# Interleaving of side work in the two feed-forward stages (tensor, vector and Pool programs), with a semaphore declaration dropped in agent attention

A Trainium2 kernel in raw Bass, reviewed for correctness before it was run.

## The reference

~~~python
import numpy as np
import jax
import jax.numpy as jnp
def _softmax(x, axis=-1):
    return jax.nn.softmax(x, axis=axis)
def _gelu(x):
    return jax.nn.gelu(x, approximate=True)
def _silu(x):
    return jax.nn.silu(x)
def _sigmoid(x):
    return jax.nn.sigmoid(x)
def _layernorm(x, axis=-1, eps=1e-05):
    m = jnp.mean(x, axis=axis, keepdims=True)
    v = jnp.var(x, axis=axis, keepdims=True)
    return (x - m) / jnp.sqrt(v + eps)
def _scatter_add(tgt, idx, src, axis=0):
    return tgt.at[idx].add(src)
def _segment_sum(src, seg, n):
    return jax.ops.segment_sum(src, seg, n)
kernel_name = 'mk_adaln_d2_jaxref_r4_48ee40'
def setup_inputs(seed: int=0):
    np.random.seed(seed)
    _w = jnp.asarray
    def _L0_attn_setup():
        import jax, jax.numpy as jnp
        import numpy as np
        B, N, C = (8, 1024, 256)
        key = jax.random.key(seed)
        k1, k2, k3 = jax.random.split(key, 3)
        x = jax.random.normal(k1, (B, N, C), dtype=jnp.float32)
        w_qkv = jax.random.normal(k2, (3 * C, C), dtype=jnp.float32) * C ** (-0.5)
        w_conv1 = jax.random.normal(k3, (C,), dtype=jnp.float32) * C ** (-0.5)
        return {'x': x, 'w_qkv': w_qkv, 'w_conv1': w_conv1}
    _L0_attn_in = _L0_attn_setup()
    def _L0_ffn_setup():
        import jax, jax.numpy as jnp
        import numpy as np
        CAP_FACTOR = 1.5
        key = jax.random.key(seed)
        ks = jax.random.split(key, 6)
        E, S, D, M = (48, 4, 256, 256)
        K = D // S
        x = jax.random.normal(ks[0], (4, 1024, D), dtype=jnp.float32)
        Wr = jax.random.normal(ks[1], (E, D), dtype=jnp.float32) * 0.02
        W1 = jax.random.normal(ks[2], (E, S, D, M), dtype=jnp.float32) * (1.0 / np.sqrt(D))
        b1 = jnp.zeros((E, S, M), dtype=jnp.float32)
        W2 = jax.random.normal(ks[3], (E, S, M, K), dtype=jnp.float32) * (1.0 / np.sqrt(M))
        b2 = jnp.zeros((E, S, K), dtype=jnp.float32)
        return {'x': x, 'Wr': Wr, 'W1': W1, 'b1': b1, 'W2': W2, 'b2': b2}
    _L0_ffn_in = _L0_ffn_setup()
    _L0_c = _w((lambda *s: np.random.randn(*s).astype(np.float32) * 0.05)(4, 256))
    _L0_wmod = _w((lambda *s: np.random.randn(*s).astype(np.float32) * 0.05)(256, 6 * 256) * 256 ** (-0.5))
    def _L1_attn_setup():
        import jax, jax.numpy as jnp
        import numpy as np
        B, N, D = (4, 1024, 256)
        H, DH = (16, 64)
        DFF = 1024
        M = 64
        EPS_KERN = 1e-06
        EPS_LN = 1e-06
        def _softmax_kernel_feats(data, proj, is_query):
            dn = 1.0 / jnp.sqrt(jnp.sqrt(jnp.float32(data.shape[-1])))
            ratio = 1.0 / jnp.sqrt(jnp.float32(proj.shape[0]))
            data_dash = jnp.einsum('bnhd,md->bnhm', data * dn, proj)
            diag = jnp.sum(jnp.square(data), axis=-1, keepdims=True) * (dn * dn) / 2.0
            if is_query:
                mx = jnp.max(data_dash, axis=-1, keepdims=True)
            else:
                mx = jnp.max(data_dash)
            return ratio * (jnp.exp(data_dash - diag - mx) + EPS_KERN)
        def _layernorm(x, g, b):
            mu = jnp.mean(x, axis=-1, keepdims=True)
            var = jnp.mean(jnp.square(x - mu), axis=-1, keepdims=True)
            return (x - mu) * jax.lax.rsqrt(var + EPS_LN) * g + b
        def _encoder_forward(x, Wq, Wk, Wv, Wo, proj, W1, b1, W2, b2, ln1_g, ln1_b, ln2_g, ln2_b):
            q = jnp.einsum('bnd,dhk->bnhk', x, Wq)
            k = jnp.einsum('bnd,dhk->bnhk', x, Wk)
            v = jnp.einsum('bnd,dhk->bnhk', x, Wv)
            qf = _softmax_kernel_feats(q, proj, True)
            kf = _softmax_kernel_feats(k, proj, False)
            kv = jnp.einsum('bnhm,bnhd->bhmd', kf, v)
            num = jnp.einsum('bnhm,bhmd->bnhd', qf, kv)
            den = jnp.einsum('bnhm,bhm->bnh', qf, jnp.sum(kf, axis=1))
            attn = num / den[..., None]
            attn_out = jnp.einsum('bnhd,hdo->bno', attn, Wo)
            out1 = _layernorm(x + attn_out, ln1_g, ln1_b)
            h = jax.nn.elu(out1 @ W1 + b1)
            ffn_out = h @ W2 + b2
            return _layernorm(out1 + ffn_out, ln2_g, ln2_b)
        key = jax.random.key(seed)
        ks = jax.random.split(key, 12)
        s = 0.02
        inp = {'x': jax.random.normal(ks[0], (B, N, D), jnp.float32), 'Wq': jax.random.normal(ks[1], (D, H, DH), jnp.float32) * s, 'Wk': jax.random.normal(ks[2], (D, H, DH), jnp.float32) * s, 'Wv': jax.random.normal(ks[3], (D, H, DH), jnp.float32) * s, 'Wo': jax.random.normal(ks[4], (H, DH, D), jnp.float32) * s, 'proj': jax.random.normal(ks[5], (M, DH), jnp.float32), 'W1': jax.random.normal(ks[6], (D, DFF), jnp.float32) * s, 'b1': jnp.zeros((DFF,), jnp.float32), 'W2': jax.random.normal(ks[7], (DFF, D), jnp.float32) * s, 'b2': jnp.zeros((D,), jnp.float32), 'ln1_g': jnp.ones((D,), jnp.float32), 'ln1_b': jnp.zeros((D,), jnp.float32), 'ln2_g': jnp.ones((D,), jnp.float32), 'ln2_b': jnp.zeros((D,), jnp.float32)}
        return inp
    _L1_attn_in = _L1_attn_setup()
    def _L1_ffn_setup():
        import jax, jax.numpy as jnp
        import numpy as np
        B, S, D_MODEL, D_FF = (4, 512, 256, 1024)
        def _quantum_transform(hidden, theta, w_real, w_imag):
            imag = w_imag * jnp.sin(theta + hidden * 0.1)
            quantum_phase = jnp.cos(theta) * w_real + jnp.sin(theta) * w_imag
            return hidden + quantum_phase * imag * 0.1
        key = jax.random.key(seed)
        ks = jax.random.split(key, 8)
        return {'x': jax.random.normal(ks[0], (B, S, D_MODEL), dtype=jnp.float32), 'W1': jax.random.normal(ks[1], (D_MODEL, D_FF), dtype=jnp.float32) * (1.0 / np.sqrt(D_MODEL)), 'b1': jnp.zeros((D_FF,), dtype=jnp.float32), 'quantum_phases': jax.random.normal(ks[2], (D_FF,), dtype=jnp.float32) * (2.0 * np.pi), 'quantum_weights_real': jax.random.normal(ks[3], (D_FF,), dtype=jnp.float32) * 0.1, 'quantum_weights_imag': jax.random.normal(ks[4], (D_FF,), dtype=jnp.float32) * 0.1, 'W2': jax.random.normal(ks[5], (D_FF, D_MODEL), dtype=jnp.float32) * (1.0 / np.sqrt(D_FF)), 'b2': jnp.zeros((D_MODEL,), dtype=jnp.float32)}
    _L1_ffn_in = _L1_ffn_setup()
    _L1_c = _w((lambda *s: np.random.randn(*s).astype(np.float32) * 0.05)(4, 256))
    _L1_wmod = _w((lambda *s: np.random.randn(*s).astype(np.float32) * 0.05)(256, 6 * 256) * 256 ** (-0.5))
    _d = {'L0_attn_x': _L0_attn_in['x'], 'L0_attn_w_qkv': _L0_attn_in['w_qkv'], 'L0_attn_w_conv1': _L0_attn_in['w_conv1'], 'L0_ffn_Wr': _L0_ffn_in['Wr'], 'L0_ffn_W1': _L0_ffn_in['W1'], 'L0_ffn_b1': _L0_ffn_in['b1'], 'L0_ffn_W2': _L0_ffn_in['W2'], 'L0_ffn_b2': _L0_ffn_in['b2'], 'L0_c': _L0_c, 'L0_wmod': _L0_wmod, 'L1_attn_Wq': _L1_attn_in['Wq'], 'L1_attn_Wk': _L1_attn_in['Wk'], 'L1_attn_Wv': _L1_attn_in['Wv'], 'L1_attn_Wo': _L1_attn_in['Wo'], 'L1_attn_proj': _L1_attn_in['proj'], 'L1_attn_W1': _L1_attn_in['W1'], 'L1_attn_b1': _L1_attn_in['b1'], 'L1_attn_W2': _L1_attn_in['W2'], 'L1_attn_b2': _L1_attn_in['b2'], 'L1_attn_ln1_g': _L1_attn_in['ln1_g'], 'L1_attn_ln1_b': _L1_attn_in['ln1_b'], 'L1_attn_ln2_g': _L1_attn_in['ln2_g'], 'L1_attn_ln2_b': _L1_attn_in['ln2_b'], 'L1_ffn_W1': _L1_ffn_in['W1'], 'L1_ffn_b1': _L1_ffn_in['b1'], 'L1_ffn_quantum_phases': _L1_ffn_in['quantum_phases'], 'L1_ffn_quantum_weights_real': _L1_ffn_in['quantum_weights_real'], 'L1_ffn_quantum_weights_imag': _L1_ffn_in['quantum_weights_imag'], 'L1_ffn_W2': _L1_ffn_in['W2'], 'L1_ffn_b2': _L1_ffn_in['b2'], 'L1_c': _L1_c, 'L1_wmod': _L1_wmod}
    _x0 = _d['L0_attn_x']
    _d['L0_attn_x'] = jax.random.normal(jax.random.fold_in(jax.random.key(seed), 1), (4, 1024, 256), dtype=_x0.dtype)
    del _x0
    return _d
def reference(L0_attn_x, L0_attn_w_qkv, L0_attn_w_conv1, L0_ffn_Wr, L0_ffn_W1, L0_ffn_b1, L0_ffn_W2, L0_ffn_b2, L0_c, L0_wmod, L1_attn_Wq, L1_attn_Wk, L1_attn_Wv, L1_attn_Wo, L1_attn_proj, L1_attn_W1, L1_attn_b1, L1_attn_W2, L1_attn_b2, L1_attn_ln1_g, L1_attn_ln1_b, L1_attn_ln2_g, L1_attn_ln2_b, L1_ffn_W1, L1_ffn_b1, L1_ffn_quantum_phases, L1_ffn_quantum_weights_real, L1_ffn_quantum_weights_imag, L1_ffn_W2, L1_ffn_b2, L1_c, L1_wmod):
    def _L0_attn_ref(x, w_qkv, w_conv1):
        import jax, jax.numpy as jnp
        import numpy as np
        B, N, C = (8, 1024, 256)
        b, n, c = x.shape
        scale = c ** (-0.5)
        qkv = jnp.einsum('bnc,dc->bnd', x, w_qkv)
        q = qkv[..., :c]
        k = qkv[..., c:2 * c]
        v = qkv[..., 2 * c:]
        agent = jnp.einsum('bnc,c->bn', q, w_conv1)
        agent_attn = jax.nn.softmax(jnp.einsum('bn,bnc->bc', agent * scale, k), axis=-1)
        agent_v = jax.nn.softmax(jnp.einsum('bc,bnc->bn', agent_attn, v), axis=-1)
        agent_v = jnp.einsum('bn,bnc->bc', agent_v, v)
        agent_tok = jax.nn.softmax(agent[:, :, None], axis=-1)
        return agent_tok * agent_v[:, None, :]
    def _L0_ffn_ref(x, Wr, W1, b1, W2, b2):
        import jax, jax.numpy as jnp
        import numpy as np
        CAP_FACTOR = 1.5
        orig_shape = x.shape
        D = x.shape[-1]
        E = Wr.shape[0]
        xf = x.reshape(-1, D)
        T = xf.shape[0]
        cap = int(CAP_FACTOR * T / E)
        logits = xf @ Wr.T
        vals, idx = jax.lax.top_k(logits.T, cap)
        w = jax.nn.softmax(vals, axis=-1)
        xg = xf[idx]
        h = jax.nn.gelu(jnp.einsum('ecd,esdm->ecsm', xg, W1) + b1[:, None], approximate=False)
        y = jnp.einsum('ecsm,esmk->ecsk', h, W2) + b2[:, None]
        y = y.reshape(E, cap, D) * w[..., None]
        out = jnp.zeros_like(xf).at[idx.reshape(-1)].add(y.reshape(-1, D))
        return out.reshape(orig_shape)
    def _L1_attn_ref(x, Wq, Wk, Wv, Wo, proj, W1, b1, W2, b2, ln1_g, ln1_b, ln2_g, ln2_b):
        import jax, jax.numpy as jnp
        import numpy as np
        B, N, D = (4, 1024, 256)
        H, DH = (16, 64)
        DFF = 1024
        M = 64
        EPS_KERN = 1e-06
        EPS_LN = 1e-06
        def _softmax_kernel_feats(data, proj, is_query):
            dn = 1.0 / jnp.sqrt(jnp.sqrt(jnp.float32(data.shape[-1])))
            ratio = 1.0 / jnp.sqrt(jnp.float32(proj.shape[0]))
            data_dash = jnp.einsum('bnhd,md->bnhm', data * dn, proj)
            diag = jnp.sum(jnp.square(data), axis=-1, keepdims=True) * (dn * dn) / 2.0
            if is_query:
                mx = jnp.max(data_dash, axis=-1, keepdims=True)
            else:
                mx = jnp.max(data_dash)
            return ratio * (jnp.exp(data_dash - diag - mx) + EPS_KERN)
        def _layernorm(x, g, b):
            mu = jnp.mean(x, axis=-1, keepdims=True)
            var = jnp.mean(jnp.square(x - mu), axis=-1, keepdims=True)
            return (x - mu) * jax.lax.rsqrt(var + EPS_LN) * g + b
        def _encoder_forward(x, Wq, Wk, Wv, Wo, proj, W1, b1, W2, b2, ln1_g, ln1_b, ln2_g, ln2_b):
            q = jnp.einsum('bnd,dhk->bnhk', x, Wq)
            k = jnp.einsum('bnd,dhk->bnhk', x, Wk)
            v = jnp.einsum('bnd,dhk->bnhk', x, Wv)
            qf = _softmax_kernel_feats(q, proj, True)
            kf = _softmax_kernel_feats(k, proj, False)
            kv = jnp.einsum('bnhm,bnhd->bhmd', kf, v)
            num = jnp.einsum('bnhm,bhmd->bnhd', qf, kv)
            den = jnp.einsum('bnhm,bhm->bnh', qf, jnp.sum(kf, axis=1))
            attn = num / den[..., None]
            attn_out = jnp.einsum('bnhd,hdo->bno', attn, Wo)
            out1 = _layernorm(x + attn_out, ln1_g, ln1_b)
            h = jax.nn.elu(out1 @ W1 + b1)
            ffn_out = h @ W2 + b2
            return _layernorm(out1 + ffn_out, ln2_g, ln2_b)
        return _encoder_forward(x, Wq, Wk, Wv, Wo, proj, W1, b1, W2, b2, ln1_g, ln1_b, ln2_g, ln2_b)
    def _L1_ffn_ref(x, W1, b1, quantum_phases, quantum_weights_real, quantum_weights_imag, W2, b2):
        import jax, jax.numpy as jnp
        import numpy as np
        B, S, D_MODEL, D_FF = (4, 512, 256, 1024)
        def _quantum_transform(hidden, theta, w_real, w_imag):
            imag = w_imag * jnp.sin(theta + hidden * 0.1)
            quantum_phase = jnp.cos(theta) * w_real + jnp.sin(theta) * w_imag
            return hidden + quantum_phase * imag * 0.1
        hidden = jnp.einsum('bsd,df->bsf', x, W1) + b1
        q = _quantum_transform(hidden, quantum_phases, quantum_weights_real, quantum_weights_imag)
        act = jax.nn.relu(q)
        return jnp.einsum('bsf,fd->bsd', act, W2) + b2
    x = L0_attn_x
    mod = (_silu(L0_c) @ L0_wmod).reshape(L0_c.shape[0], 6, 1, -1)
    sa, ca, ga, sb, cb, gb = (mod[:, 0], mod[:, 1], mod[:, 2], mod[:, 3], mod[:, 4], mod[:, 5])
    ga = (2 * (ga >= 0) - 1) * jnp.maximum(jnp.abs(ga), 0.25)
    gb = (2 * (gb >= 0) - 1) * jnp.maximum(jnp.abs(gb), 0.25)
    h = _layernorm(x, axis=-1) * (1 + ca) + sa
    x = x + ga * _L0_attn_ref(h, L0_attn_w_qkv, L0_attn_w_conv1)
    h = _layernorm(x, axis=-1) * (1 + cb) + sb
    x = x + gb * _L0_ffn_ref(h, L0_ffn_Wr, L0_ffn_W1, L0_ffn_b1, L0_ffn_W2, L0_ffn_b2)
    mod = (_silu(L1_c) @ L1_wmod).reshape(L1_c.shape[0], 6, 1, -1)
    sa, ca, ga, sb, cb, gb = (mod[:, 0], mod[:, 1], mod[:, 2], mod[:, 3], mod[:, 4], mod[:, 5])
    ga = (2 * (ga >= 0) - 1) * jnp.maximum(jnp.abs(ga), 0.25)
    gb = (2 * (gb >= 0) - 1) * jnp.maximum(jnp.abs(gb), 0.25)
    h = _layernorm(x, axis=-1) * (1 + ca) + sa
    x = x + ga * _L1_attn_ref(h, L1_attn_Wq, L1_attn_Wk, L1_attn_Wv, L1_attn_Wo, L1_attn_proj, L1_attn_W1, L1_attn_b1, L1_attn_W2, L1_attn_b2, L1_attn_ln1_g, L1_attn_ln1_b, L1_attn_ln2_g, L1_attn_ln2_b)
    h = _layernorm(x, axis=-1) * (1 + cb) + sb
    x = x + gb * _L1_ffn_ref(h, L1_ffn_W1, L1_ffn_b1, L1_ffn_quantum_phases, L1_ffn_quantum_weights_real, L1_ffn_quantum_weights_imag, L1_ffn_W2, L1_ffn_b2)
    return x
_drawn_inputs = setup_inputs
def setup_inputs(seed=0):
    import zlib
    import numpy as np
    out = dict(_drawn_inputs(seed))
    spreads = {'L0_ffn_b1': (0.0, 0.8),
     'L0_ffn_b2': (0.0, 2.0),
     'L1_attn_b1': (0.0, 1.594),
     'L1_attn_b2': (0.0, 0.352),
     'L1_attn_ln1_g': (1.0, 0.567),
     'L1_attn_ln1_b': (0.0, 0.355),
     'L1_attn_ln2_g': (1.0, 0.6),
     'L1_attn_ln2_b': (0.0, 0.333),
     'L1_ffn_b1': (0.0, 0.48),
     'L1_ffn_b2': (0.0, 0.322)}
    factors = {'L0_ffn_Wr': 8.0,
     'L0_ffn_W1': 8.0,
     'L0_ffn_W2': 8.0,
     'L1_attn_Wq': 64.0,
     'L1_attn_Wk': 8.0,
     'L1_attn_Wv': 6.716,
     'L1_attn_Wo': 6.695,
     'L1_attn_proj': 64.0,
     'L1_ffn_quantum_phases': 64.0,
     'L1_ffn_quantum_weights_real': 64.0,
     'L1_ffn_quantum_weights_imag': 64.0,
     'L1_attn_W1': 2.704}
    for name, (base, spread) in spreads.items():
        noise = np.random.default_rng([zlib.crc32(name.encode()), seed]).standard_normal(out[name].shape)
        drawn = base * np.exp(spread * noise) if base else spread * noise
        out[name] = jnp.asarray(drawn.astype(out[name].dtype))
    for name, factor in factors.items():
        out[name] = (out[name] * factor).astype(out[name].dtype)
    return out
~~~

## The kernel before

This version passed the check below.

Parts that the change does not touch are left out, as marked.

~~~python
from contextlib import ExitStack
import concourse.bass as bass
from concourse import mybir
ALU = mybir.AluOpType
ACT = mybir.ActivationFunctionType
AX = mybir.AxisListType
F32 = mybir.dt.float32
F32R = mybir.dt.float32r
U32 = mybir.dt.uint32
P = 128
B, N, D = 4, 1024, 256
T = B * N
NT = T // P
TB = N // P
KD = D // P
G = 4
GT = G * P
NG = NT // G
E, S, M = 48, 4, 256
KS = D // S
CAP = int(1.5 * T / E)
H, DH, MF = 16, 64, 64
HD = H * DH
CH = HD // P
DFF = 1024
CF = DFF // P
LN_EPS = 1e-5
ENC_EPS = 1e-6
KERN_EPS = 1e-6
DN = float(DH) ** -0.25
GATE_MIN = 0.25
SA, CA, GA, SB, CB, GB = range(6)
PI2_HI, PI2_LO = 6.28125, 0.0019353071795864769
ROUND = 12582912.0
LOWEST = -3.0e38
# ... lines 36 to 55 left out
class Maker:
    def __init__(self, nc, ctx):
        self.nc, self.ctx, self.signals = nc, ctx, []
    def sb(self, name, shape, dt=F32):
        return self.ctx.enter_context(self.nc.sbuf_tensor(name, shape, dt))
    def ps(self, name, shape, dt=F32):
        return self.ctx.enter_context(self.nc.psum_tensor(name, shape, dt))
    def sem(self, name):
        handle = self.nc.alloc_semaphore(name=name)
# ... lines 65 to 177 left out
def agent_attention(nc, mk, g):
    with ExitStack() as ctx:
# ... lines 180 to 212 left out
        with nc.Block() as block:
            @block.vector
            def _(dve):
# ... lines 216 to 222 left out
                def normalise(v, b):
                    layer_norm_stats(v, g.spare, st, mv, var, TB, lambda j: g.x[:, bass.ds(b * TB + j, 1), :], LN_EPS, var_ready)
                    dve.wait_ge(rstd_ready, b + 1)
                    for j in range(TB):
# ... lines 227 to 257 left out
                    pool.wait_ge(normalised, b + 1)
                    pool.tensor_tensor(rows, rows, mod[:, bass.ds(b, 1), CA, :].to_broadcast([P, TB, D]), ALU.mult).then_inc(scaled, 1)
                    pool.wait_ge(scaled, b + 1)
                    pool.tensor_tensor(rows, rows, mod[:, bass.ds(b, 1), SA, :].to_broadcast([P, TB, D]), ALU.add).then_inc(rows_ready, 1)
            @block.scalar
            def _(act):
                act.wait_ge(w_done, 1)
                act.activation(wkT[:], w_ps[:, 0, :].rearrange("p (k d) -> p k d", k=KD), ACT.Copy).then_inc(w_copied, 1)
                act.activation(wvT[:], w_ps[:, 1, :].rearrange("p (k d) -> p k d", k=KD), ACT.Copy).then_inc(w_copied, 1)
            @block.tensor
            def _(pe):
                for half in range(2):
                    for k in range(KD):
                        for j in range(KD):
                            last = pe.transpose(w_ps[:, half, k * D + j * P:k * D + (j + 1) * P],
                                                g.wqkv[:, 2 + 2 * half + j, k * P:(k + 1) * P], g.ident[:])
                last.then_inc(w_done, 1)
                pe.wait_ge(wb, 1)
                for k in range(KD):
                    last = pe.matmul(probe_ps[:, 0:D], wconv_b[:, k, :], g.wqkv[:, k, :], start=(k == 0), stop=(k == KD - 1))
                last.then_inc(probe_done, 1)
                with pe.Fori(0, B) as b:
                    pe.wait_ge(masked_ready, b + 1)
                    for j in range(TB):
                        last = pe.matmul(mix_ps[0:B, bass.ds(b, 1), :], masked[:, 1, j, :], h[:, bass.ds(b * TB + j, 1), :],
                                         start=(j == 0), stop=(j == TB - 1))
                    last.then_inc(mix_done, 1)
        own = mk.sem("ab_dve")
        tp_done, tp_copied, keys_done, exp_done, attn_done, attnT_done = (
            mk.sem("mixT_done"), mk.sem("mixT_copied"), mk.sem("keys_done"), mk.sem("keys_exp"), mk.sem("attn_done"),
            mk.sem("attnT_done"))
        spread_done, probe2_done = mk.sem("spread_done"), mk.sem("value_probe_done")
        score_max, row_max, peak_ready, peak_done, neg_ready, score_exp, sums_done, masked2, mix2 = (
            mk.sem("score_max"), mk.sem("row_max"), mk.sem("peak_ready"), mk.sem("peak_done"), mk.sem("neg_ready"),
            mk.sem("score_exp"), mk.sem("sums_done"), mk.sem("masked2"), mk.sem("mix2"))
        mixT2_done, spread2_done, value_done, tok_exp, tok_diff = (
            mk.sem("mixT2_done"), mk.sem("spread2_done"), mk.sem("value_done"), mk.sem("tok_exp"), mk.sem("tok_diff"))
        def spread(v, dve):
            for k in range(KD):
                v.mark(dve.tensor_copy(mixT_b[:, k], mixT[:, k, :].unsqueeze(2).to_broadcast([P, B, P])))
            v.sync()
        with nc.Block() as block:
            @block.vector
            def _(dve):
                v = Steps(dve, own)
                dve.sem_inc(mix2, 1)
                dve.wait_ge(tp_done, 1)
                dve.tensor_copy(mixT[:], tiny_ps[:, 0:KD * B].rearrange("p (k b) -> p k b", k=KD)).then_inc(tp_copied, 1)
                dve.wait_ge(keys_done, 1)
                v(dve.reduce_max(small[0:B, 0:1], wide_ps[0:B, 0, :], AX.X))
                v(dve.tensor_scalar(small[0:B, 1:2], small[0:B, 0:1], -1.0, None, ALU.mult))
                dve.sem_inc(attn_done, 1)
                dve.wait_ge(exp_done, 1)
                v(dve.reciprocal(small[0:B, 3:4], small[0:B, 2:3]))
                v(dve.tensor_scalar(keys[:], keys[:], small[0:B, 3:4], None, ALU.mult))
                dve.sem_inc(attn_done, 1)
                dve.wait_ge(attnT_done, 1)
                v(dve.tensor_copy(mixT[:], tiny_ps[:, 0:KD * B].rearrange("p (k b) -> p k b", k=KD)))
                spread(v, dve)
                dve.sem_inc(spread_done, 1)
                dve.wait_ge(probe2_done, 1)
                v(dve.tensor_copy(value_probe[:], wide_ps[:]))
                first = v.n
                with dve.Fori(0, B) as b:
                    v = Steps(dve, own, b * 3 + first)
                    v(dve.tensor_tensor(prod[:], h[:, bass.ds(b * TB, TB), :],
                                        value_probe[:, bass.ds(b, 1), :].to_broadcast([P, TB, D]), ALU.mult))
                    v(dve.tensor_reduce(score[:, bass.ds(b * TB, TB)], prod[:], AX.X, ALU.add))
                    v(dve.tensor_reduce(peak[:, bass.ds(b, 1)], score[:, bass.ds(b * TB, TB)], AX.X, ALU.max))
                v = Steps(dve, own, first + 3 * B)
                dve.sem_inc(score_max, 1)
                dve.wait_ge(row_max, 1)
# ... lines 330 to 345 left out
                dve.sem_inc(sums_done, 1)
                dve.wait_ge(mixT2_done, 1)
                v(dve.tensor_copy(mixT[:], tiny_ps[:, 0:KD * B].rearrange("p (k b) -> p k b", k=KD)))
                v(dve.reciprocal(inv_sum[:], tiny_ps[:, 260:260 + B]))
                spread(v, dve)
                dve.sem_inc(spread2_done, 1)
                dve.wait_ge(tok_exp, 1)
                v(dve.reciprocal(score[:], tok[:]))
                v(dve.tensor_tensor(tok[:], tok[:], score[:], ALU.mult))
                dve.wait_ge(value_done, 1)
                for b in range(B):
                    v.mark(dve.scalar_tensor_tensor(gated[:, b, :], wide_ps[:, b, :], inv_sum[:, b:b + 1],
# ... lines 358 to 365 left out
            def _(act):
# ... lines 367 to 373 left out
                last.then_inc(score_exp, 1)
                act.activation(tok[:], tok[:], ACT.Exp).then_inc(tok_exp, 1)
            @block.tensor
            def _(pe):
# ... lines 378 to 407 left out
                pe.wait_ge(sums_done, 2)
                mixT_of(mix, mixT2_done)
                pe.wait_ge(spread2_done, 1)
                for b in range(B):
                    for k in range(KD):
                        last = pe.matmul(wide_ps[:, b, :], mixT_b[:, k, b, :], wvT[:, k, :],
                                         start=(k == 0), stop=(k == KD - 1))
                last.then_inc(value_done, 1)
RING = 8
TOP = 8
def expert_choice(nc, mk, g, a):
    HALF = T // 2
    LOW = 64
    ROWS = LOW + E
    with ExitStack() as ctx:
# ... lines 423 to 429 left out
        h_dram = nc.dram_tensor("h_dram", (T, D), F32, kind="Internal").ap()
        sum_dram = nc.dram_tensor("sum_dram", (T, D), F32, kind="Internal").ap()
# ... lines 432 to 437 left out
        with ExitStack() as c2:
            r = Maker(nc, c2)
            logits = r.sb("logits", [ROWS, HALF])
            with ExitStack() as c3:
# ... lines 442 to 461 left out
                with nc.Block() as block:
# ... lines 463 to 505 left out
                    def _(dve):
# ... lines 507 to 511 left out
                        with dve.Fori(0, B) as b:
                            for k in range(2):
                                v = Steps(dve, own, (2 * b + k) * per)
                                tile = lambda j: g.x[:, bass.ds(b * TB + k * G + j, 1), :]
                                layer_norm_stats(v, g.spare, st, mv, var, G, tile, LN_EPS, var_ready)
                                dve.wait_ge(rstd_ready, 2 * b + k + 1)
# ... lines 518 to 622 left out
        with ExitStack() as c2:
            t = Maker(nc, c2)
            XG = 8
# ... lines 626 to 639 left out
            LAST = E // RING - 1
# ... lines 641 to 646 left out
            with nc.Block() as block:
# ... lines 648 to 712 left out
                def _(pe):
# ... lines 714 to 727 left out
                    def down(e, q):
                        pe.wait_ge(gelu_done, e + 1)
                        pe.matmul(y_ps[:, q % 2, 0:D], g.ones[0:1, :], b2_row[:, q, :], start=True, stop=False)
                        for s in range(S):
                            cols = slice(s * KS, (s + 1) * KS)
                            for c in range(KD):
                                last = pe.matmul(y_ps[:, q % 2, cols], act_h[:, q % 2, s * KD + c, :], w2[:, q, s, c, :],
                                                 start=False, stop=(s == S - 1 and c == KD - 1))
                        last.then_inc(down_done, 1)
                    turn(0, 0)
# ... lines 738 to 746 left out
        with ExitStack() as c2:
            t = Maker(nc, c2)
            PARTS = 4
# ... lines 750 to 773 left out
class Heads:
    USES = KD + CH
    SQ = 4
    def __init__(self, mk, t, tag):
        sem = lambda n: mk.sem(f"{tag}_{n}")
        pair = lambda n, shape: (t.sb(f"{tag}_{n}_hi", shape, F32R), t.sb(f"{tag}_{n}_lo", shape, F32R))
        self.turned, self.w = pair("turned", [P, KD, GT]), pair("w", [P, KD, HD])
        self.scaled = t.sb(f"{tag}_scaled", [P, CH, GT])
# ... lines 782 to 828 left out
    def project(self, pe, n, rows, ident, half_heads, before=None):
        uses = n * self.USES
        def take(i):
            if i < 2 and before:
                before(i)
            pe.wait_ge(self.free, uses + i + 1)
# ... lines 835 to 857 left out
def performer(nc, mk, g, a):
    USES = Heads.USES
    with ExitStack() as ctx:
        t = Maker(nc, ctx)
        h_dram = nc.dram_tensor("h1_dram", (T, D), F32, kind="Internal").ap()
        y_dram = nc.dram_tensor("y1_dram", (T, D), F32, kind="Internal").ap()
# ... lines 864 to 870 left out
        with ExitStack() as c1:
# ... lines 872 to 877 left out
            with ExitStack() as c2:
                t = Maker(nc, c2)
                RING = 4
# ... lines 881 to 899 left out
                TURNS = NG // RING
# ... lines 901 to 906 left out
                with nc.Block() as block:
# ... lines 908 to 924 left out
                    def _(pool):
                        def power(n):
                            pool.wait_ge(var_ready, n + 1)
                            rsqrt_rows(pool, rstd, var, g.minus_half, G, rstd_ready)
# ... lines 929 to 933 left out
                        pool.sem_inc(carried, 1)
                        power(0)
                        power(1)
                        keys(0)
                        def body(n, i, r, last):
                            if not last or i + 2 < RING:
                                power(n + 2)
                            if not last or i + 1 < RING:
                                keys(n + 1)
                        groups(pool, body)
                    @block.vector
                    def _(dve):
# ... lines 946 to 963 left out
                        def prepare(v, n, i, r, b):
                            tile = lambda j: g.x[:, bass.ds(n * G + j, 1), :]
                            layer_norm_stats(v, g.spare, st, mv, var, G, tile, LN_EPS, var_ready)
                            dve.wait_ge(rstd_ready, n + 1)
# ... lines 968 to 975 left out
                            dve.tensor_tensor(rows, rows, mod[:, bass.ds(b, 1), SA, :].to_broadcast([P, G, D]),
                                              ALU.add).then_inc(h_ready, 1)
                        def shift(v, n, k):
                            for j in range(G):
                                dve.wait_ge(dash_done, n * G + j + 1)
# ... lines 981 to 1000 left out
                        def add_sums(v, n, k, b, ref=None):
                            for c in range(CH):
                                if c == 2 and ref:
                                    ref()
                                a_out = a_sum[:, bass.ds(b, 1), c, :]
# ... lines 1006 to 1023 left out
                        prepare(v, 1, 1, 0, 0)
                        shift(v, 0, 0)
                        refer(v, 0, 0, 0)
                        first = v.n
                        PREP, SHIFT, SUMS = 3 * G + 1, 2 * G + 1, 2 * CH
                        per = RING * (PREP + SHIFT + SUMS) + RING // 2 * (1 + 3 + 1)
                        def body(n, i, r, last):
# ... lines 1031 to 1038 left out
                            if more:
                                shift(v, n + 1, (i + 1) % 2)
                            add_sums(v, n, i % 2, b, (lambda: refer(v, n + 1, (i + 1) % 2, b + i % 2)) if more else None)
                            assert last or i < RING - 1 or v.n == per, (v.n, per)
                        groups(dve, body)
# ... lines 1044 to 1064 left out
                    def _(pe):
# ... lines 1066 to 1078 left out
                        def sums(n, i, b, alone):
# ... lines 1080 to 1083 left out
                            for c in range(CH):
                                if c < 2 and not alone:
                                    pe.wait_ge(free, (n + 1) * USES + CH + c + 1 + 2)
                                else:
# ... lines 1088 to 1092 left out
                            for j in range(G):
                                last = pe.matmul(h_sum_ps[:, 0:D + 1], g.ones[:], hk[:, i, j, :],
                                                 start=(k == 0 and j == 0), stop=(k == 1 and j == G - 1))
                            if k:
                                last.then_inc(h_sum_done, 1)
                        keys(0, 0, None)
                        def body(n, i, r, last):
                            more = not last or i + 1 < RING
                            if more:
                                keys(n + 1, (i + 1) % RING, lambda c: pe.wait_ge(sums_used, n * CH + c + 1))
                            sums(n, i, r * (RING // 2) + i // 2, not more)
                        groups(pe, body)
# ... lines 1105 to 1200 left out
        with ExitStack() as c2:
# ... lines 1202 to 1209 left out
            y = t.sb("y1", [P, 2, G, D])
            top, shift, total, inv = t.sb("q_top", [P, H]), t.sb("q_shift", [P, H]), t.sb("q_total", [P, H]), t.sb("q_inv", [P, H])
            dash_ps = t.ps("q_dash_ps", [P, HD])
            turn_ps = t.ps("q_turn_ps", [P, CH, P])
# ... lines 1214 to 1220 left out
            with nc.Block() as block:
# ... lines 1222 to 1254 left out
                def _(dve):
                    dve.sem_inc(dash_used, 1)
                    by_head = lambda ap: ap.rearrange("p (h m) -> p h m", h=H)
                    v = Steps(dve, own)
                    PER = 6
                    def shift_tile(n, j, group):
                        dve.wait_ge(dash_done, n + 1)
                        v(dve.tensor_reduce(top[:], by_head(dash_ps[:]), AX.X, ALU.max))
                        if j % G == 0:
                            dve.wait_ge(heads.diag_copied, group + 2)
                        v(dve.tensor_tensor(shift[:], top[:], heads.half_diag[:, j // G % 2, j % G, :], ALU.add))
                        v(dve.tensor_tensor(by_head(dash[:, j % 2, :]), by_head(dash_ps[:]),
                                            shift[:].unsqueeze(2).to_broadcast([P, H, MF]), ALU.subtract))
                        dve.sem_inc(dash_used, 1)
                        dve.sem_inc(shifted, 1)
# ... lines 1270 to 1290 left out
                    def body(b, last):
                        for j in range(TB):
                            n = b * TB + j
                            v.start(n * PER + first)
                            if j % G == 1 and (not last or j + 3 < TB):
                                heads.turned_low(dve, 2 * b + j // G + 1)
                            if not last or j + 2 < TB:
# ... lines 1298 to 1305 left out
                def _(act):
# ... lines 1307 to 1316 left out
                    def body(b, last):
                        for j in range(TB):
                            n = b * TB + j
                            new_group = j % G == 1 and (not last or j + 3 < TB)
                            if new_group:
                                group, place = 2 * b + j // G + 1, 1 - j // G
# ... lines 1323 to 1331 left out
                def _(pe):
# ... lines 1333 to 1354 left out
                    def body(b, last):
                        for j in range(TB):
                            n = b * TB + j
                            ahead = not last or j + 3 < TB
                            if j % G == 1 and ahead:
                                k = j // G
                                project(2 * b + k + 1, 1 - k, 16 * (b + k + 1))
# ... lines 1362 to 1374 left out
RINGS = 4
PLACES = KD + CF
class Ffn:
    WORK = 4
    HID_CREDIT = 2
    def __init__(self, nc, mk, t, tag):
        sb, ps, sem = (lambda n, *s: t.sb(f"{tag}_{n}", *s)), (lambda n, *s: t.ps(f"{tag}_{n}", *s)), (lambda n: mk.sem(f"{tag}_{n}"))
        pair = lambda n, shape: (sb(n + "_hi", shape, F32R), sb(n + "_lo", shape, F32R))
        self.rows = sb("rows", [P, 2, G, D])
        self.rowsT, self.hid = pair("rowsT", [P, KD, GT]), pair("hid", [P, 2, CF, GT])
# ... lines 1385 to 1404 left out
    def load_weights(self, sp, w1, w2):
        (raw1, *_), (raw2, *_) = self.raw_weights()
        sp.dma_start(raw1.rearrange("p (k n) -> p k n", k=KD), w1.rearrange("(k p) n -> p k n", p=P)).then_inc(self.weights_in, 16)
        sp.dma_start(raw2.rearrange("p (c n) -> p c n", c=CF), w2.rearrange("(c p) n -> p c n", p=P)).then_inc(self.weights_in, 16)
    def weights_high_part(self, act):
        act.wait_ge(self.weights_in, 32)
        for raw, high, _ in self.raw_weights():
            act.activation(high, raw, ACT.Copy).then_inc(self.weights_high, 1)
    def weights_low_part(self, dve, i):
        raw, high, low = self.raw_weights()[i]
        dve.wait_ge(self.weights_high, i + 1)
        dve.tensor_tensor(low, raw, high.bitcast(F32), ALU.subtract).then_inc(self.weights_low, 1)
    def products(self, pe, out, w, x, start, stop):
        pe.matmul(out, w[0], x[0], start=start, stop=False)
        pe.matmul(out, w[0], x[1], start=False, stop=False)
        return pe.matmul(out, w[1], x[0], start=False, stop=stop)
    def take(self, pe, n, i):
        pe.wait_ge(self.act_free, n * PLACES + i + 1)
        pe.wait_ge(self.dve_free, n * PLACES + i + 1)
    def turn(self, pe, n, k, ident):
        pe.wait_ge(self.rows_ready, n + 1)
        for i in range(KD):
            self.take(pe, n, i)
            for j in range(G):
                last = pe.transpose(self.ring[:, self.place(k, i), j * P:(j + 1) * P], self.rows[:, k, j, i * P:(i + 1) * P], ident)
            last.then_inc(self.full, 1)
    def up(self, pe, n, k, down=()):
        down = iter(down)
        pe.wait_ge(self.dve_free, n * PLACES + KD + RINGS)
        for c in range(CF):
            self.take(pe, n, KD + c)
            for d in range(KD):
                last = self.products(pe, self.ring[:, self.place(k, KD + c), :], [w[:, d, c * P:(c + 1) * P] for w in self.w1],
                                     [x[:, d, :] for x in self.rowsT], d == 0, d == KD - 1)
            last.then_inc(self.full, 1)
            if c % 2 == 0 and c:
                next(down, None)
    def back_down(self, pe, n, k):
        pe.wait_ge(self.hid_low, (n + 1) * CF + self.WORK)
        for j in range(G):
            pe.wait_ge(self.down_used, n * G + j + 1)
            for c in range(CF):
                last = self.products(pe, self.down[:, j, 0:D], [h[:, k, c, j * P:(j + 1) * P] for h in self.hid],
                                     [w[:, c, :] for w in self.w2], c == 0, c == CF - 1)
            last.then_inc(self.down_done, 1)
            yield
    def tensor_program(self, pe, ident, b_loop):
        self.turn(pe, 0, 0, ident)
        pe.wait_ge(self.weights_low, 1)
        self.up(pe, 0, 0)
        self.turn(pe, 1, 1, ident)
        pe.wait_ge(self.weights_low, 2)
        def body(b, last):
            for k in range(2):
                n = 2 * b + k
                down = self.back_down(pe, n, k)
                if k == 0 or not last:
                    self.up(pe, n + 1, 1 - k, down)
                if not last:
                    self.turn(pe, n + 2, k, ident)
                for _ in down:
                    pass
        b_loop(pe, body)
    def turned_high(self, act, n, k):
        for i in range(KD):
            act.wait_ge(self.full, n * PLACES + i + 1)
            act.activation(self.rowsT[0][:, i, :], self.ring[:, self.place(k, i), :], ACT.Copy).then_inc(self.act_free, 1)
    def turned_low(self, dve, n, k):
        for i in range(KD):
            dve.wait_ge(self.act_free, n * PLACES + i + 1 + RINGS)
            dve.tensor_tensor(self.rowsT[1][:, i, :], self.ring[:, self.place(k, i), :], self.rowsT[0][:, i, :].bitcast(F32),
                              ALU.subtract).then_inc(self.dve_free, 1)
    def hidden_high(self, act, n, k, c):
        act.wait_ge(self.hid_ready, n * CF + c + 1 + self.HID_CREDIT)
        act.activation(self.hid[0][:, k, c, :], self.work[:, c % self.WORK, :], ACT.Copy).then_inc(self.hid_high, 1)
    def hidden_low(self, pool, n, k, meanwhile={}):
        for c in range(CF):
            if c in meanwhile:
# ... lines 1483 to 1488 left out
def elu_ffn(nc, mk, g, a, y_dram):
    with ExitStack() as ctx:
# ... lines 1491 to 1502 left out
        gained, shifted = mk.sem("elu_gained"), mk.sem("elu_shifted")
        spread = lambda i: vec[:, i:i + 1, :].to_broadcast([P, G, D])
        with nc.Block() as block:
            @block.sync
# ... lines 1507 to 1518 left out
                        load(2 * b + k + 2, k)
            @block.gpsimd
            def _(pool):
                pool.wait_ge(small_in, 96)
                def power(norms):
                    pool.wait_ge(f.var_ready, norms + 1)
                    rsqrt_rows(pool, f.rstd, f.var, g.minus_half, G, f.rstd_ready)
                def gain(n, k):
                    pool.wait_ge(f.normed, n + 1)
                    pool.tensor_tensor(f.rows[:, k], f.rows[:, k], spread(LN1_G), ALU.mult).then_inc(gained, 1)
                def shift(n, k):
                    pool.wait_ge(gained, n + 1)
                    pool.tensor_tensor(f.rows[:, k], f.rows[:, k], spread(LN1_B), ALU.add).then_inc(f.rows_ready, 1)
                def finish(n, k, b):
                    wait_apart(pool, f.gated, n + 1, f.passed)
                    pool.tensor_tensor(f.back[:], f.back[:], gate_b[:, bass.ds(b, 1), :].to_broadcast([P, G, D]), ALU.add).then_inc(shifted, 1)
                    wait_apart(pool, shifted, n + 1, f.passed)
                    x = g.x[:, bass.ds(b * TB + k * G, G), :]
                    pool.tensor_tensor(x, x, f.back[:], ALU.add).then_inc(f.back_used, 1)
                def add_bias(n, k):
                    pool.wait_ge(base_used, n + 1)
                    pool.wait_ge(f.rows_ready, n + 1)
                    pool.tensor_tensor(base[:, k], f.rows[:, k], spread(B2), ALU.add).then_inc(base_ready, 1)
                power(0)
                power(1)
                for k in range(2):
                    gain(k, k)
                    shift(k, k)
                pool.wait_ge(f.weights_low, 2)
                add_bias(0, 0)
                f.hidden_low(pool, 0, 0)
                def body(b, last):
                    for k in range(2):
                        n = 2 * b + k
                        if not last:
                            f.hidden_low(pool, n + 1, 1 - k, {0: lambda: power(2 + 2 * n), 3: lambda: gain(n + 2, k),
                                                              5: lambda: shift(n + 2, k)})
                            add_bias(n + 1, 1 - k)
                            power(3 + 2 * n)
                            finish(n, k, b)
                        else:
                            if k == 0:
                                f.hidden_low(pool, n + 1, 1 - k)
                                add_bias(n + 1, 1 - k)
                            power(2 + 2 * n - k)
                            finish(n, k, b)
                batches(pool, body)
            @block.scalar
            def _(act):
                act.wait_ge(small_in, 96)
                act.sem_inc(f.act_free, RINGS)
                f.weights_high_part(act)
                def up(n, k):
                    f.turned_high(act, n, k)
                    for c in range(CF):
                        act.wait_ge(f.dve_free, n * PLACES + KD + c + 1 + RINGS)
                        act.wait_ge(f.hid_ready, n * CF + c + 1)
                        act.activation(e[:, c % 2, :], f.ring[:, f.place(k, KD + c), :], ACT.Exp,
                                       bias=b1[:, c:c + 1]).then_inc(f.act_free, 1)
                        if c:
                            f.hidden_high(act, n, k, c - 1)
                    f.hidden_high(act, n, k, CF - 1)
                up(0, 0)
                def body(b, last):
                    up(2 * b + 1, 1)
                    if not last:
                        up(2 * b + 2, 0)
                batches(act, body)
            @block.vector
            def _(dve):
                v = Steps(dve, f.own)
                dve.sem_inc(f.dve_free, RINGS)
                dve.sem_inc(f.down_used, G)
                dve.sem_inc(f.hid_ready, f.HID_CREDIT)
                dve.sem_inc(f.hid_low, f.WORK)
                dve.sem_inc(f.back_used, 1)
                dve.sem_inc(base_used, 2)
                def prepare(v, n, k, b, norms, based=None):
                    dve.wait_ge(y_in[k], 16 * (b + 1))
                    if based is not None:
                        dve.wait_ge(base_ready, based)
                    layer_norm_stats(v, g.spare, f.st, f.mv, f.var, G, lambda j: y[:, k, j, :], ENC_EPS, f.var_ready)
                    yield
                    dve.wait_ge(f.rstd_ready, norms + 1)
                    for j in range(G):
                        v.mark(dve.tensor_scalar(f.rows[:, k, j, :], y[:, k, j, :], f.mv[:, j, 0:1], f.rstd[:, j:j + 1],
                                                 ALU.subtract, ALU.mult))
                    v.sync()
                    dve.sem_inc(f.normed, 1)
                def hidden(v, n, k, meanwhile=()):
                    meanwhile = iter(meanwhile)
                    for c in range(CF + 1):
                        if c < CF:
                            dve.wait_ge(f.full, n * PLACES + KD + c + 1)
                            dve.wait_ge(f.hid_low, n * CF + c + 1)
                            dve.tensor_scalar(r[:, c % f.WORK, :], f.ring[:, f.place(k, KD + c), :], b1_less[:, c:c + 1], -1.0,
                                              ALU.add, ALU.max).then_inc(f.dve_free, 1)
                        if c:
                            dve.wait_ge(f.dve_free, n * PLACES + KD + c + RINGS)
                            dve.wait_ge(f.act_free, n * PLACES + KD + c + RINGS)
                            part = r[:, (c - 1) % f.WORK, :]
                            dve.scalar_tensor_tensor(part, e[:, (c - 1) % 2, :], 1.0, part, ALU.min, ALU.add).then_inc(f.hid_ready, 1)
                        if c in (1, 3):
                            next(meanwhile, None)
                    for _ in meanwhile:
                        pass
                def result(v, n, k, b, norms):
                    dve.wait_ge(f.back_used, n + 1)
                    dve.wait_ge(base_ready, n + 1)
                    for j in range(G):
                        dve.wait_ge(f.down_done, n * G + j + 1)
                        v.mark(dve.tensor_tensor(f.back[:, j, :], f.down[:, j, 0:D], base[:, k, j, :], ALU.add))
                    v.sync()
                    dve.sem_inc(f.down_used, G)
                    dve.sem_inc(base_used, 1)
                    layer_norm_stats(v, g.spare, f.st, f.mv, f.var, G, lambda j: f.back[:, j, :], ENC_EPS, f.var_ready)
                    dve.wait_ge(f.rstd_ready, norms + 1)
                    for j in range(G):
                        v.mark(dve.tensor_scalar(f.back[:, j, :], f.back[:, j, :], f.mv[:, j, 0:1], f.rstd[:, j:j + 1],
                                                 ALU.subtract, ALU.mult))
                    v.sync()
                    dve.tensor_tensor(f.back[:], f.back[:], gate_g[:, bass.ds(b, 1), :].to_broadcast([P, G, D]),
                                      ALU.mult).then_inc(f.gated, 1)
                for k in range(2):
                    for _ in prepare(v, k, k, 0, k):
                        pass
                dve.wait_ge(small_in, 96)
                v.mark(dve.tensor_scalar(b1_less[:], b1[:], -1.0, None, ALU.add))
                v.sync()
                f.weights_low_part(dve, 0)
                f.turned_low(dve, 0, 0)
                f.weights_low_part(dve, 1)
                hidden(v, 0, 0)
                v.mark(dve.tensor_tensor(gate_g, mod[:, :, GA, :], vec[:, LN2_G:LN2_G + 1, :].to_broadcast([P, B, D]), ALU.mult))
                v.mark(dve.tensor_tensor(gate_b, mod[:, :, GA, :], vec[:, LN2_B:LN2_B + 1, :].to_broadcast([P, B, D]), ALU.mult))
                v.sync()
                f.turned_low(dve, 1, 1)
                first = v.n
                PREP, RES = 3 * G, 4 * G
# ... lines 1658 to 1674 left out
def wave_ffn(nc, mk, g, a, out):
    TURN = 1.0 / (2.0 * 3.141592653589793)
    FULL = 6.283185
    with ExitStack() as ctx:
# ... lines 1679 to 1690 left out
        with nc.Block() as block:
# ... lines 1692 to 1703 left out
            def _(pool):
                spread = lambda i, b: mod[:, bass.ds(b, 1), i, :].to_broadcast([P, G, D])
                def power(n):
                    pool.wait_ge(f.var_ready, n + 1)
                    rsqrt_rows(pool, f.rstd, f.var, g.minus_half, G, f.rstd_ready)
                def gain(n, k, b):
                    wait_apart(pool, f.normed, n + 1, f.passed)
                    pool.tensor_tensor(f.rows[:, k], f.rows[:, k], spread(CB, b), ALU.mult).then_inc(gained, 1)
                def shift(n, k, b):
                    wait_apart(pool, gained, n + 1, f.passed)
                    pool.tensor_tensor(f.rows[:, k], f.rows[:, k], spread(SB, b), ALU.add).then_inc(f.rows_ready, 1)
                def finish(n, k, b):
# ... lines 1716 to 1719 left out
                    pool.tensor_tensor(x, x, f.back[:], ALU.add).then_inc(x_ready, 1)
                power(0)
                power(1)
                for k in range(2):
                    gain(k, k, 0)
                    shift(k, k, 0)
                f.hidden_low(pool, 0, 0)
                def body(b, last):
                    for k in range(2):
                        n = 2 * b + k
                        if not last:
                            power(n + 2)
                            gain(n + 2, k, b + 1)
                            f.hidden_low(pool, n + 1, 1 - k, {1: lambda: shift(n + 2, k, b + 1)})
                        elif k == 0:
                            f.hidden_low(pool, n + 1, 1 - k)
                        finish(n, k, b)
                batches(pool, body)
            @block.scalar
            def _(act):
# ... lines 1740 to 1745 left out
                def up(n, k):
                    f.turned_high(act, n, k)
                    used = lambda c: act.wait_ge(f.dve_free, n * PLACES + KD + c + 1 + RINGS)
                    for c in range(CF + 4):
                        if c < CF:
# ... lines 1751 to 1773 left out
            def _(dve):
# ... lines 1775 to 1781 left out
                def prepare(v, n, k, b):
                    tile = lambda j: g.x[:, bass.ds(b * TB + k * G + j, 1), :]
                    layer_norm_stats(v, g.spare, f.st, f.mv, f.var, G, tile, LN_EPS, f.var_ready)
                    yield
# ... lines 1786 to 1864 left out
def program(nc, a, out):
    with ExitStack() as ctx:
# ... lines 1867 to 1873 left out
        g.mod_dram = nc.dram_tensor("mod_dram", (2, B, 6 * D), F32, kind="Internal").ap()
# ... lines 1875 to 1883 left out
_INS = ["L0_attn_x", "L0_attn_w_qkv", "L0_attn_w_conv1", "L0_ffn_Wr", "L0_ffn_W1", "L0_ffn_b1", "L0_ffn_W2", "L0_ffn_b2",
# ... lines 1885 to 1888 left out
def kernel(**inputs):
# ... lines 1890 to 1895 left out
    for name in _INS:
        a = _np.ascontiguousarray(inputs[name])
        arrays[f"in_{name}_dram"] = a
        args[name] = nc.dram_tensor(f"in_{name}_dram", a.shape, _mybir.dt.from_np(a.dtype), kind="ExternalInput").ap()
    out = nc.dram_tensor("out_0_dram", (B, N, D), F32, kind="ExternalOutput").ap()
# ... lines 1901 to 1904 left out
~~~

## The change

The change retunes where side work sits inside the eight-chunk hidden-layer loop. On the tensor engine, the down products of group n are issued after up chunks 3, 5 and 7 of group n+1. In the ELU stage, the vector engine takes the next group's layer-norm statistics and normalisation after chunks 0 and 2, and Pool applies gain and shift before chunks 2 and 4, so the next rows are ready earlier for the transposes. The `tok_diff` semaphore, which nothing uses, is removed.

~~~diff
--- before.py
+++ after.py
@@ -289,10 +289,10 @@
         spread_done, probe2_done = mk.sem("spread_done"), mk.sem("value_probe_done")
         score_max, row_max, peak_ready, peak_done, neg_ready, score_exp, sums_done, masked2, mix2 = (
             mk.sem("score_max"), mk.sem("row_max"), mk.sem("peak_ready"), mk.sem("peak_done"), mk.sem("neg_ready"),
             mk.sem("score_exp"), mk.sem("sums_done"), mk.sem("masked2"), mk.sem("mix2"))
-        mixT2_done, spread2_done, value_done, tok_exp, tok_diff = (
-            mk.sem("mixT2_done"), mk.sem("spread2_done"), mk.sem("value_done"), mk.sem("tok_exp"), mk.sem("tok_diff"))
+        mixT2_done, spread2_done, value_done, tok_exp = (
+            mk.sem("mixT2_done"), mk.sem("spread2_done"), mk.sem("value_done"), mk.sem("tok_exp"))
         def spread(v, dve):
             for k in range(KD):
                 v.mark(dve.tensor_copy(mixT_b[:, k], mixT[:, k, :].unsqueeze(2).to_broadcast([P, B, P])))
             v.sync()
@@ -1436,9 +1436,9 @@
             for d in range(KD):
                 last = self.products(pe, self.ring[:, self.place(k, KD + c), :], [w[:, d, c * P:(c + 1) * P] for w in self.w1],
                                      [x[:, d, :] for x in self.rowsT], d == 0, d == KD - 1)
             last.then_inc(self.full, 1)
-            if c % 2 == 0 and c:
+            if c % 2 and c > 1:
                 next(down, None)
     def back_down(self, pe, n, k):
         pe.wait_ge(self.hid_low, (n + 1) * CF + self.WORK)
         for j in range(G):
@@ -1550,10 +1550,10 @@
                 def body(b, last):
                     for k in range(2):
                         n = 2 * b + k
                         if not last:
-                            f.hidden_low(pool, n + 1, 1 - k, {0: lambda: power(2 + 2 * n), 3: lambda: gain(n + 2, k),
-                                                              5: lambda: shift(n + 2, k)})
+                            f.hidden_low(pool, n + 1, 1 - k, {0: lambda: power(2 + 2 * n), 2: lambda: gain(n + 2, k),
+                                                              4: lambda: shift(n + 2, k)})
                             add_bias(n + 1, 1 - k)
                             power(3 + 2 * n)
                             finish(n, k, b)
                         else:
@@ -1617,9 +1617,9 @@
                             dve.wait_ge(f.dve_free, n * PLACES + KD + c + RINGS)
                             dve.wait_ge(f.act_free, n * PLACES + KD + c + RINGS)
                             part = r[:, (c - 1) % f.WORK, :]
                             dve.scalar_tensor_tensor(part, e[:, (c - 1) % 2, :], 1.0, part, ALU.min, ALU.add).then_inc(f.hid_ready, 1)
-                        if c in (1, 3):
+                        if c in (0, 2):
                             next(meanwhile, None)
                     for _ in meanwhile:
                         pass
                 def result(v, n, k, b, norms):
~~~

## The check

The check is the build for the chip, then a run in the instruction-level simulator with its race detector on. The run must end, and the outputs must be finite and agree with the reference within bounds. The ways it can end:

A. it passes
B. a data race: two accesses to the same memory (SBUF, PSUM or DRAM) that nothing orders, a PSUM bank conflict among them
C. a semaphore race: a wait that different increments can meet, or an increment or clear that is not ordered with a wait and can change what the wait sees
D. deadlock or hang: instructions wait on each other for ever, whether the build finds the cycle, the simulator stops, or the run times out
E. NaN or inf turns up in an output or on the way
F. wrong values: finite, but they differ from the reference by more than the check allows
G. a read of memory that was never written or still holds another tile's data, or an access out of bounds
H. the build refuses the kernel: no space, an operand or instruction that the hardware rules do not allow, or a check of the builder such as low-precision accumulation
I. the chip stops the program with an error

## The review, before the run

Only issue order within each engine moves; no semaphore count, operand or address changes. The risk is a cycle between in-order engines, or a buffer that was protected only by the old position. Below, the body handles group n while the hidden work is for n+1.

**Vector and Pool, ELU.** After r[0], `prepare` for n+2 waits on `y_in` and `base_ready`, then computes statistics.
- `base_ready` for group n comes from `add_bias`, which Pool issues before the `power` that result(n-1) already waited for. It is satisfied on arrival.
- `y_in` needs only a load into a y half whose last reader was an earlier `normed`. The load's own wait is in lines left out.
- `power(2 + 2 * n)` sits at Pool chunk 0, before any `hid_high` wait, and needs only these statistics.
- The second half, after chunk 2, waits for `rstd_ready` from that `power`. No cycle.

**Pool gain at chunk 2.** It waits for `normed` n+3.
- Pool has first finished low parts 0 and 1. Part 1 needs ACT's high part 1, which follows exp(2). That needs r[2] and, through the credit of 2, additions 0 and 1.
- The vector engine issues r[2] and addition 1 before the normalisation in iteration 2, so nothing waits on gain.
- r[4] and r[5] need low parts 0 and 1 (credit `WORK = 4`), already done. r[6] needs part 2, after gain. No cycle.
- Shift at chunk 4 waits only on Pool's own `gained`. `rows_ready` comes earlier than before.

**Generator trips.** `prepare` has one yield; `c in (0, 2)` gives two `next` calls and completes it. The order of `v` steps is unchanged, so `own` counts and the per-trip constants hold.

**Shared statistics (`f.st`, `f.mv`, `f.var`, `f.rstd`).** result(n-1) ends its reads with `v.sync()`, and Pool's read of `var` is covered by the `rstd_ready` wait. Starting one chunk sooner opens nothing.

**`f.rows[:, k]`.** Its old readers are the transposes of n, ordered through `full`, `act_free` and `turned_low`, and `add_bias(n)`, ordered through `base_ready`. Neither depends on the chunk position.

**Tensor engine, both stages.** `c % 2 and c > 1` fires at 3, 5 and 7: three calls, as before at 2, 4 and 6. The fourth down product still follows `turn`, or drains in `for _ in down`.
- Up chunk 3 takes ring use i = 5, so it needs only the two transposed places freed.
- Chunk 5 needs chunks 0 and 1 consumed; chunk 7 needs chunks 0 to 3.
- In the ELU stage those consumers do not wait for down(n): `result` takes its `down_done` waits outside `hidden`, and down 3 already depended on chunk 7.
- The prologue passes an empty `down`, and `next(down, None)` is harmless.

**PSUM and `hid`.** Ring and down tiles are separate; `down_used` is still taken before each down write. In the ELU stage, group n+2 reuses `hid[:, k]` only after result(n) has waited for all four down products and the vector engine has then raised `hid_ready`. `rowsT` is overwritten only after `turn`, which still follows all of up(n+1).

**Semaphore races.** In steady state each semaphore concerned is raised by one engine. The vector engine's initial credit on `hid_low` precedes Pool's increments through the `hid_ready` and `hid_high` chain.

**`tok_diff`.** Every visible use is of `tok_exp` and the other names in the tuple; no signal or wait on `tok_diff` appears. A leftover use would be a NameError at build.

**Numerics.** Same instructions and same accumulation order within each PSUM group.

**Least trusted place.** The wave stage shares `up`, and its vector loop is mostly left out. It would hang only if it waited for down 1 before consuming chunk 1, or for down 2 before consuming chunk 3. Pool's `finish` after `hidden_low` suggests that results come after the hidden loop, as in the ELU stage.

Chances: A 93%, B 2%, C 1%, D 2%, E 0.3%, F 0.7%, G 0.3%, H 0.5%, I 0.2%.

Forecast: A

## The result

The version passed the check.

## Which parts matter

Each of these was run through the same check:

- the change without its part at lines 293 to 294 (from `mixT2_done, spread2_done, value_done, tok_exp, tok_diff = (`) of the kernel before: passed the check
- the change without its part at lines 1440 to 1440 (from `if c % 2 == 0 and c:`) of the kernel before: passed the check
- the change without its part at lines 1554 to 1555 (from `f.hidden_low(pool, n + 1, 1 - k, {0: lambda: power(2 + 2 * n), 3: lamb`) of the kernel before: passed the check

## Why

Every moved step sits at an issue position, and waits on counts order the data. Below, n is the group finished in the body and n+1 the group in the hidden loop.

**Vector engine against Pool in `elu_ffn`.** This is the riskiest place, because the vector engine waits inside the chunk loop for Pool, and Pool waits for the vector engine.

- In code order the vector engine issues r[0], then the first half of `prepare`, which raises `var_ready`.
- Later, after r[2] and addition 1, the second half waits at `dve.wait_ge(f.rstd_ready, norms + 1)`.
- Pool answers from `0: lambda: power(2 + 2 * n)`, placed before its first low part, so within this body the answer needs only those statistics.

Small slips here would hang (both not run):

- With `power` keyed at 3 and gain moved behind it, Pool would first need low part 2. ACT issues exp(3) before `hidden_high` of part 2, and exp(3) waits for r[3]. The vector engine would still be held in iteration 2, before r[3]. The old place, after chunk 3, would have allowed key 3; the new place allows at most 2.
- With the first half at chunk 4, r[4] waits at `dve.wait_ge(f.hid_low, n * CF + c + 1)`. Under the credit `WORK = 4` that means low part 0, which Pool issues after `power`.

**Gain before Pool chunk 2.** It waits for the (n+3)th `normed`, raised in vector iteration 2. To reach that point the vector engine needs no low part of group n+1, since r[0] to r[3] are covered by the credit of 4. r[6] is the first to need low part 2, and it comes after the normalisation. The shift before chunk 4 waits only on Pool's own `gained`.

**`f.rows[:, k]` and the statistics.** The bias sum that reads the old rows is ordered by `base_ready`. The transposes that read them are ordered by the chain from `full` to `turned_low`. `f.var` is rewritten only after the previous `rstd_ready` wait. On Pool the norm numbers still run 0 to 15 in order; the vector engine's calls in the body are in lines left out, which the change does not touch.

**Tensor engine.** `if c % 2 and c > 1:` fires at 3, 5 and 7: three calls, as at 2, 4 and 6 before. The generator yields four times, and the fourth product falls to `for _ in down`. The call stands after `last.then_inc(self.full, 1)`, so the up group of that chunk is closed before a down group opens. Chunk 7 is use 9 of the ring and, with four places, needs use 5, which is chunk 3. That consumer does not wait for down products of group n in the ELU stage.

**`tok_diff`.** A remaining use would raise a NameError at build. The version built and passed.

**What the runs decide.** The version before passed, and so did the change without the semaphore part, without the tensor part and without the Pool part. The vector schedule (0, 2) therefore passes the check with Pool keys 3 and 5 as well as 2 and 4, and with either tensor schedule, each tried with the other parts in place. Left out alone, none of these three parts is needed for the rest to pass; leaving out two together was not run.

**What they do not settle.** The vector part was never left out by itself: (1, 3) with Pool keys 2 and 4 is not run, though the counts above show no cycle. The vector loop of the wave stage and the outer ELU loop are in lines left out, so their safety rests on the pass. No run shows whether the change saves time.

## On a chip

The simulator pass gives no speed on a chip. The Trainium skill's TensorE page says that the array falls back to half clock after an idle window of about 3.4 µs, so whether the new spacing of down products helps would have to be measured; that rests on the skill page, and no chip run is shown.

## The review in hindsight

The forecast was right. The deciding step was to walk the vector engine, ACT and Pool chunk by chunk with the credits: r[4] and r[5] need low parts 0 and 1, r[6] needs part 2, and `power(2 + 2 * n)` needs, within its body, only the statistics issued after r[0]. That ruled out the cycle that the earlier waits could have made. The ring arithmetic for chunks 3, 5 and 7 and the count of `next` calls were also done with numbers.

One argument has a small gap. For `base_ready` the review says that `add_bias` comes before "the `power` that result(n-1) already waited for. It is satisfied on arrival." For n = 0 there is no result(-1). There the wait rests on Pool's prologue line `add_bias(0, 0)`, which stands before `f.hidden_low(pool, 0, 0)` and needs nothing from the body. The conclusion holds.

The review showed that the chosen keys work but did not say how far they are from failing. By the counts, which no run tested, the vector move cut the latest workable key for `power` from 3 to 2. The wave stage was rightly named as least trusted, since its vector loop is left out.

## What to carry to other kernels

When side work moves inside a chunk loop shared by several in-order engines, count for each moved wait which chunk the holder must reach first and which credits cover the waiter until then. Work out the latest position that is still free of a cycle, because moving one engine's wait earlier can narrow the choice on another engine. For a generator advanced at chosen chunks, count its yields against the `next` calls and find the line that drains the rest. A run with a single part left out shows whether the rest passes the check without that part; combinations not run, and a part never left out, remain argued from the code.
